# A change to a kernel

A Trainium2 kernel in raw Bass. Each change is traced through the code before it is run; then its result is given, and at the end why.

## The inputs

From the reference program:

~~~python
kernel_name = 'mk_pixart_seq_d1_seqx_r4_8f379d'
~~~

The reference program's inputs, by name, type and shape:

~~~text
x: float32 [8, 512, 256]
cond_1024: float32 [8, 256]
ctx_1024: float32 [8, 64, 256]
L0_xcond_ln_gamma: float32 [256]
L0_xcond_ln_beta: float32 [256]
L0_xcond_Wq: float32 [256, 256]
L0_xcond_Wk: float32 [256, 256]
L0_xcond_Wv: float32 [256, 256]
L0_xcond_router_W: float32 [768, 3]
L0_xcond_router_b: float32 [3]
L0_xcond_e_w1: float32 [3, 768, 512]
L0_xcond_e_b1: float32 [3, 512]
L0_xcond_e_w2: float32 [3, 512, 256]
L0_xcond_e_b2: float32 [3, 256]
L0_xcond_gate_w1: float32 [768, 256]
L0_xcond_gate_b1: float32 [256]
L0_xcond_gate_w2: float32 [256, 256]
L0_xcond_gate_b2: float32 [256]
L0_xcond_out_w: float32 [256, 256]
L0_xcond_out_b: float32 [256]
~~~

## The kernel

This version passes the check below. Parts that the changes do not touch are left out, as marked.

~~~python
from contextlib import ExitStack
import concourse.bass as bass
from concourse import mybir
F32 = mybir.dt.float32
F32R = mybir.dt.float32r
ALU = mybir.AluOpType
ACT = mybir.ActivationFunctionType
AX_X = mybir.AxisListType.X
PART = 128
LN_EPS = 1e-05
SPLIT_PASSES = ((0, 0), (0, 1), (1, 0))
HI, LO = 0, 1
def build(nc, x, cond, ctx, ln_gamma, ln_beta, Wq, Wk, Wv, router_W, router_b,
          e_w1, e_b1, e_w2, e_b2, gate_w1, gate_b1, gate_w2, gate_b2, out_w, out_b, out):
    B, T, H = x.shape
    NP = ctx.shape[1]
    E, _, R = e_w1.shape
    KC = H // PART
    NT = T // PART
    GB = H // PART
    EB = R // PART
    NB = GB + E * EB
    NCOL = NB * PART
    RP = 4
    TURN0 = 2
    NPAIR = B // 2
    assert 2 * NP == PART and B * NP == 512 and T == 512 and KC == 2
    FIRST = [0] + [GB + EB * e for e in range(E)]
    COUNT = [GB] + [EB] * E
    COLS = [slice(f * PART, (f + n) * PART) for f, n in zip(FIRST, COUNT)]
    NG = 1 + E
    GROUP_OF = [g for g in range(NG) for _ in range(COUNT[g])]
    STATS_SLOT = 7
    QUADS = 4
    QROWS = PART // QUADS
    assert QUADS * KC * QROWS == H
    LAG = 2
    SLOTS = B * NB
    EARLY = 2
    es = ExitStack()
    with es:
        def sb(name, shape, dt=F32):
            return es.enter_context(nc.sbuf_tensor(name, shape, dt))
        def sem(name):
            return es.enter_context(nc.semaphore(name))
        xn = sb("xn", [PART, NT, H])
        NJ = T // QROWS
        xq = sb("xq", [PART, NJ, H // QUADS])
        quad = sb("quad", [PART, NJ, H // QUADS])
        xhat0 = quad[:, :, :].rearrange("p j c -> p (j c)").rearrange("p (t h) -> p t h", t=NT)
        quad_blocks = quad[:, :, :].rearrange("p j (k a) -> p k j a", k=KC)
        xq_blocks = xq[:, :, :].rearrange("p j (k a) -> p k j a", k=KC)
        w1n = sb("w1n", [PART, 2, KC, NCOL], F32R)
        VCOL = RP + NCOL
        VCOLS = [slice(RP + c.start if g else 0, RP + c.stop) for g, c in enumerate(COLS)]
        vw_pair = sb("vw_pair", [PART, 2, VCOL], F32R)
        vw = sb("vw", [PART, 2, VCOL], F32R)
        w2 = sb("w2", [PART, 2, E * EB, H], F32R)
        gw2 = sb("gw2", [PART, 2, GB, H], F32R)
        SC = NP + RP
        qkr = sb("qkr", [PART, 2, KC, B, SC], F32R)
        HRING = 3
        h = sb("h", [PART, HRING, 2, T], F32R)
        warm = h[:, HRING - 1, LO, 0:2 * PART]
        hf = sb("hf", [PART, 2, T])
        nx = sb("nx", [PART, 2, 2, KC, T], F32R)
        nxf = sb("nxf", [PART, KC, T])
        nxf_blocks = nxf[:, :, :].rearrange("p k (j b) -> p k j b", b=QROWS)
        sm_d = sb("sm_d", [PART, NT, SC])
        sm_e = sb("sm_e", [PART, NT, SC])
        wcat = sb("wcat", [PART, NT, 2, NP], F32R)
        wT = sb("wT", [PART, 2, T], F32R)
        b2o = sb("b2o", [PART, KC, E])
        gb2_half = sb("gb2_half", [PART, KC])
# ... lines 75 to 81 stand in the diff
        router_rows = hf[0:RK, 0, PART:PART + E * PART]
        gw2_raw = hf[:, 1, :].rearrange("p (k n) -> p k n", k=GB)
        cols = sb("cols", [PART, NROWS])
        C_B1, C_GAMMA, C_BETA = 0, NB, NB + KC
        C_B2 = C_BETA + KC
        C_COND = C_B2 + E * KC
        C_GB2 = C_COND + B * KC
        C_OUTB = C_GB2 + KC
        zb = sb("zb", [PART, NB, B])
        wr = sb("wr", [PART, 3 * KC, RP])
        rb_bc = sb("rb_bc", [8, E])
        lb = sb("lb", [8, RP])
        lb_diag = sb("lb_diag", [8, B, RP])
        lb_bc = sb("lb_bc", [PART, B, RP])
        stats = sb("stats", [PART, NT, 6])
        mv = sb("mv", [PART, NT, 2])
        ve = sb("ve", [PART, NT])
        rstd = sb("rstd", [PART, NT])
        minus_half = sb("minus_half", [PART, NT])
        red = sb("red", [PART, 3, NT])
        red3 = sb("red3", [PART, 4, NT])
        lgn = sb("lgn", [PART, NT, RP])
        lg = sb("lg", [PART, NT, RP])
        lgd = sb("lgd", [PART, NT, RP])
        lge = sb("lge", [PART, NT, RP])
        ph = sb("ph", [PART, QROWS])
        phT = sb("phT", [PART, QROWS])
        ph_et = ph[:, 0:E * NT].rearrange("p (e t) -> p t e", t=NT)
        xhat_dram = nc.dram_tensor("xhat_dram", [T, H], F32, kind="Internal").ap()
        prob_dram = nc.dram_tensor("prob_dram", [E, T], F32, kind="Internal").ap()
        raw = ExitStack()
        w1v = raw.enter_context(nc.sbuf_tensor("w1v", [PART, KC, VCOL], F32))
        vT = raw.enter_context(nc.sbuf_tensor("vT", [PART, KC, B * NP], F32))
        STAGES = 3
        stage = raw.enter_context(nc.sbuf_tensor("stage", [PART, STAGES, KC, 512], F32))
# ... lines 117 to 128 left out
        p_bc = [work[:, 3072:3584], p_bc12[:, 0, :], p_bc12[:, 1, :]]
# ... lines 130 to 137 left out
        vT_lo = sb("vT_lo", [PART, KC, B * NP], F32R)
# ... lines 139 to 145 left out
        vT_hi = work_hi[:, KC * VGATE:KC * VGATE + KC * (B * NP - PART)] \
            .rearrange("p (k n) -> p k n", k=KC)
        VSPLITS = ("w1v1", "w1v2", "w1v3", "w1v0", "vT")
        VSPLIT = {n: i + 1 for i, n in enumerate(VSPLITS)}
        bank = [es.enter_context(nc.psum_tensor(f"bank{i}", [PART, 512], F32)) for i in range(8)]
# ... lines 151 to 154 left out
        ZB, AB, MB = (0, 1, 2), (3, 4, 5), (6, 7)
        s_x = sem("s_x")
        s_xhw, s_xhr, s_turn, s_xq = (sem(n) for n in ("s_xhw", "s_xhr", "s_turn", "s_xq"))
        s_pw, s_pbc, s_phc = sem("s_pw"), sem("s_pbc"), sem("s_phc")
        s_rows, s_ctx, s_wk, s_wq, s_wv = (sem(n) for n in ("s_rows", "s_ctx", "s_wk", "s_wq", "s_wv"))
        s_wr, s_ow, s_owq, s_gw2 = (sem(n) for n in ("s_wr", "s_ow", "s_owq", "s_gw2"))
        s_w1v = [sem(f"s_w1v{c}") for c in range(NG)]
        s_stage = [sem(f"s_stage{i}") for i in range(STAGES)]
        s_dup = [sem(f"s_dup{c}") for c in range(NG)]
        s_out = sem("s_out")
        s_pool0 = sem("s_pool0")
        s_prep = sem("s_prep")
        s_warm = sem("s_warm")
        s_pv = sem("s_pv")
        s_pa = sem("s_pa")
        s_w1hi, s_w1lo = sem("s_w1hi"), sem("s_w1lo")
        s_gwhi, s_gwlo = sem("s_gwhi"), sem("s_gwlo")
        s_zbc = sem("s_zbc")
        s_zb = sem("s_zb")
        s_b2p, s_b2o = sem("s_b2p"), sem("s_b2o")
        s_vwp, s_phi, s_plo = sem("s_vwp"), sem("s_phi"), sem("s_plo")
        s_vhi, s_vlo = sem("s_vhi"), sem("s_vlo")
        s_ewT, s_ewc = sem("s_ewT"), sem("s_ewc")
        s_fold, s_fhi, s_flo = sem("s_fold"), sem("s_fhi"), sem("s_flo")
        s_ve, s_rstd, s_xhat = sem("s_ve"), sem("s_rstd"), sem("s_xhat")
# ... lines 180 to 185 stand in the diff
        s_h = sem("s_h")
        s_hlo = sem("s_hlo")
        s_w2 = sem("s_w2")
        s_acc = sem("s_acc")
        s_comb = sem("s_comb")
        s_tg = sem("s_tg")
        s_gate, s_tgp, s_pair, s_base = (sem(n) for n in ("s_gate", "s_tgp", "s_pair", "s_base"))
        s_y, s_yq, s_xb = sem("s_y"), sem("s_yq"), sem("s_xb")
        s_o = sem("s_o")
        s_vc = sem("s_vc")
        blk = es.enter_context(nc.Block())
        staged = [("n", 0), ("c", 0), ("n", 1), ("c", 1), ("w2", 0), ("n", 2), ("c", 2), ("w2", 1),
                  ("n", 3), ("c", 3), ("w2", 2)]
        assert NG == 4
        def stage_of(kind, g):
            u = staged.index((kind, g))
            transfers = sum(QUADS if k == "n" else 1 for k, _ in staged[u % STAGES:u + 1:STAGES])
            return u % STAGES, (s_stage[u % STAGES], 16 * transfers)
        FIRST_PLAN = {2: ["vwp2", "ewT0", "split2"], 3: ["fold0"], 4: ["zb2"], 5: ["ewT1"],
                      6: ["xT", "split3"], 7: ["fold1"], 8: ["vwp3", "zb3", "vsplit1"], 9: ["ewT2", "vsplit2"], 10: ["sc"],
                      11: ["fold2", "vsplit3"], 12: ["wt", "vsplit0"], 13: ["lg"]}
        SECOND_PLAN = {0: ["vsplit4"], 3: ["nx", "vwp0"], 4: ["vwp1"], 5: ["sc"], 7: ["vwp2"], 8: ["wt"], 10: ["lg"],
                       11: ["vwp3"]}
        EVEN_PLAN = {1: ["nx"], 5: ["sc"], 8: ["wt"], 10: ["lg"]}
        ODD_PLAN = {1: ["nx"],2: ["vwp0"],3: ["vwp1"],  5: ["sc"],  7: ["vwp2"],8: ["wt"], 10: ["lg"], 11: ["vwp3"]}
        def plan(engine, b, j, when):
            nxt = b + 1
            at = FIRST_PLAN if b == 0 else SECOND_PLAN if b == 1 else ODD_PLAN if b % 2 == 1 else EVEN_PLAN
            steps = []
            for now in at.get(j, ()) if nxt < B else ():
                name = now.rstrip("0123456789")
                n = int(now[len(name):] or 0)
                args, pre, post = {
                    "xT": ((nxt,), {"act": ["nx_hi"], "dve": ["nx_full", "nx_lo"]}, {}),
                    "nx": ((nxt,), {"act": ["nx_hi"], "dve": ["nx_lo"]}, {}),
                    "sc": ((nxt,), {"act": ["cross", "exp"], "dve": ["score_max"]}, {"dve": ["weights"]}),
                    "wt": ((nxt,), {"act": ["wT_copy"]}, {}),
                    "lg": ((nxt,), {"act": ["exp_router"], "dve": ["router_max"]}, {"dve": ["router_prob"]}),
                    "vwp": (((b + 1) // 2, n), {"act": ["pair_hi"], "dve": ["pair_lo"]}, {}),
                    "ewT": ((n,), {"act": ["ew_copy"]}, {}),
                    "fold": ((n,), {"act": ["fold_hi"], "dve": ["fold_lo"]}, {}),
                    "zb": ((n,), {"dve": ["z_bias"]}, {}),
                    "split": ((n,), {}, {"act": ["w1_hi"], "dve": ["w1_lo"]}),
                    "vsplit": ((n,), {}, {"act": ["v_hi"], "dve": ["v_lo"]}),
                }[name]
                if engine == "pe":
                    steps += [(name, *args)] if when == "pre" and "split" not in name and name != "nx" else []
                else:
# ... lines 234 to 239 stand in the diff
                if b == 0 and j in (1, 2):
                    steps.append(("stats" if j == 1 else "normalise", 1))
                if b >= 1 and j == 3:
                    steps.append(("y_turn", b - 1))
                if b + 2 < B and j in (STATS_SLOT, STATS_SLOT + 2):
                    steps.append(("stats" if j == STATS_SLOT else "normalise", b + 2))
                if 1 <= b < B - 2 and j == NB - 1:
                    steps.append(("x_turn", b + 2))
                if b == 1 and j == 2:
                    steps.append(("x_turn", 2))
            return steps
        def run_plan(steps, engine, b, j, when):
            for name, *args in plan(engine, b, j, when):
                steps[name](*args)
        PREP = {n: i + 1 for i, n in enumerate(
            ("wkT", "wqT", "gT", "pT0", "pT1", "qk0", "cols", "qk1", "lb", "vT0", "lb_bc", "vT1"))}
        PV = {n: i + 1 for i, n in enumerate(("wkT", "pT0", "cols", "qk0", "lb", "qk1", "lb_bc"))}
        PA = {n: i + 1 for i, n in enumerate(("wqT", "gT", "pT1", "qk0", "qk1", "vT0", "vT1"))}
        def score_parts(half):
            return bank[MB[half]][:, 0:4 * SC].rearrange("p (t a n) -> p t a n", t=2, a=2)
        def quad_rows(v):
            return v.rearrange("(q k a) -> k q a", k=KC, a=QROWS)
        def quad_cols(m):
            return m.rearrange("p (q k a) -> p k q a", k=KC, a=QROWS)
        small = {"gate_b1": (C_B1, gate_b1.rearrange("(r c) -> r c", c=PART)),
# ... lines 265 to 277 left out
        def load_rows(eng, name):
            first, src = small[name]
            dst = rows[first:first + src.shape[0], :]
# ... lines 281 to 283 left out
        def quad_view(tokens, q):
            cols = slice(q * (H // QUADS), (q + 1) * (H // QUADS))
            return tokens.rearrange("(j b) h -> b j h", b=QROWS)[:, :, cols]
        def half_tokens(m):
            return slice(m * NJ // KC, (m + 1) * NJ // KC)
# ... lines 289 to 291 left out
        def _(sp):
# ... lines 293 to 317 left out
            def store_p(b):
# ... lines 319 to 322 left out
                for q in range(QUADS):
                    part = slice(q * QROWS, (q + 1) * QROWS)
                    sp.dma_start(rows_et[:, part], phT[q * QROWS:q * QROWS + E * NT, :]).then_inc(s_pw, 16)
            def load_p(b):
# ... lines 327 to 332 left out
                sp.dma_start(p_bc12[:, :, :].rearrange("p e t -> p (e t)"),
                             prob_dram[1:E].rearrange("e t -> (e t)").partition_broadcast(PART)).then_inc(s_pbc, 16)
            def first_layer(g, part):
                w = gate_w1 if g == 0 else e_w1[g - 1]
                return w[part * H:(part + 1) * H, :]
            def square(w):
                return w.rearrange("(k p) n -> p k n", p=PART)
            def load_w1v(g):
                sp.dma_start(w1v[:, :, RP + COLS[g].start:RP + COLS[g].stop], square(first_layer(g, 1))).then_inc(s_w1v[g], 16)
# ... lines 342 to 365 left out
            def load_vw(b, g):
                sp.wait_ge(s_plo, NG * (b // 2) + g + 1)
                sp.wait_ge(s_phi, NG * (b // 2) + g + 1)
                if b >= 1:
                    sp.wait_ge(s_z, NB * (b - 1) + FIRST[g] + COUNT[g])
                r = NP * (b % 2)
                for half in range(2):
                    sp.dma_start(vw[NP * half:NP * (half + 1), :, VCOLS[g]].bitcast(F32),
                                 vw_pair[r:r + NP, :, VCOLS[g]].bitcast(F32)).then_inc(s_dup[g], 16)
# ... lines 375 to 439 left out
        def _(pe):
            readers = {}
            def take(i, last_reader=None):
                if i in readers:
                    pe.wait_ge(*readers[i])
                readers[i] = last_reader
                return bank[i]
            def split_product(dst, pairs, first=True, last=True):
                n = len(pairs) * len(SPLIT_PASSES)
                i = 0
                for lhs, rhs in pairs:
                    for a, c in SPLIT_PASSES:
                        mm = pe.matmul(dst, lhs(a), rhs(c), start=first and i == 0, stop=last and i == n - 1)
                        i += 1
                return mm
            def x_transpose(b):
                pe.wait_ge(s_xhat, b + 1)
                for k in range(KC):
                    dst = take(MB[k], (s_nf, KC * b + k + 1))
                    for t in range(NT):
                        mm = pe.transpose(dst[:, t * PART:(t + 1) * PART], xhat0[:, t, k * PART:(k + 1) * PART],
                                          ident[:, :])
                mm.then_inc(s_xT, 1)
            def nx_lhs(b, k, t):
                return lambda part: nx[:, b % 2, part, k, t * PART:(t + 1) * PART]
            def scores(b):
                pe.wait_ge(s_nlo, KC * (b + 1))
                pe.wait_ge(s_nhi, KC * (b + 1))
                for t in range(NT):
                    if t % 2 == 0:
                        dst = take(MB[t // 2], (s_s, 2 * b + t // 2 + 1))
                    o = dst[:, (t % 2) * 2 * SC:(t % 2 + 1) * 2 * SC]
                    for k in range(KC):
                        pe.matmul(o, nx_lhs(b, k, t)(HI), qkr[:, :, k, b, :], start=k == 0, stop=False,
                                  skip_group_check=True)
                        mm = pe.matmul(o[:, 0:SC], nx_lhs(b, k, t)(LO), qkr[:, HI, k, b, :], start=False,
                                       stop=k == KC - 1, skip_group_check=True)
                mm.then_inc(s_sc, 1)
            def w_transpose(b):
# ... lines 479 to 481 left out
                dst = take(MB[1], (s_wT, b + 1))
                for t in range(NT):
                    mm = pe.transpose(dst[:, t * PART:(t + 1) * PART].bitcast(F32R),
                                      wcat[:, t, :, :].rearrange("p a n -> p (a n)"), ident_r[:, :])
                mm.then_inc(s_wt, 1)
            def logits(b):
                pe.wait_ge(s_wT, b + 1)
                pe.wait_ge(s_dup[0], 32 * (b + 1))
                dst = take(MB[1], (s_lgin, b + 1))
                for t in range(NT):
                    mm = pe.matmul(dst[:, 2 * t * RP:2 * (t + 1) * RP], wT[:, b % 2, t * PART:(t + 1) * PART],
                                   vw[:, :, 0:RP], start=True, stop=True)
                mm.then_inc(s_lg, 1)
            def pair_product(pair, g):
                pe.wait_ge(s_w1v[g], 16)
                done = (s_plo, NG * pair + g + 1)
                dst = take((PAIR_BANK if pair else FIRST_PAIR_BANK)[g], done)
# ... lines 499 to 501 left out
                if pair == 0:
                    for k in range(KC):
                        mm = pe.matmul(dst[:, 0:n], vT[:, k, 0:PART], w1v[:, k, VCOLS[g]],
                                       start=k == 0, stop=k == KC - 1)
                else:
# ... lines 507 to 510 left out
                    first = (pair - 1) * PART
                    v = (vT_hi[:, :, first:first + PART], vT_lo[:, :, PART + first:2 * PART + first])
                    w = (w1v_hi[g], w1v_lo[:, :, VCOLS[g]])
                    mm = split_product(dst[:, 0:n], [(lambda part, k=k: v[part][:, k, :],
                                                      lambda part, k=k: w[part][:, k, :]) for k in range(KC)])
                mm.then_inc(s_vwp, 1)
            def w2_transpose(e):
# ... lines 518 to 520 left out
                for k in range(KC):
                    dst = take(MB[k], (s_ewc, KC * e + k + 1))
                    for i in range(EB):
                        mm = pe.transpose(dst[:, i * PART:(i + 1) * PART], raw[:, i, k * PART:(k + 1) * PART],
                                          ident[:, :])
                mm.then_inc(s_ewT, 1)
            def w2_fold(e):
                pe.wait_ge(s_ewc, KC * (e + 1))
                pe.wait_ge(s_owq, KC)
                for i in range(EB):
                    if i % 2 == 0:
                        dst = take(MB[i // 2], (s_flo, 2 * e + i // 2 + 1))
                    for k in range(KC):
                        mm = pe.matmul(dst[:, (i % 2) * H:(i % 2 + 1) * H], ewT[:, k, i * PART:(i + 1) * PART],
                                       ow_raw[:, k, :], start=k == 0, stop=k == KC - 1)
                    if i % 2 == 1:
                        mm.then_inc(s_fold, 1)
            def anchor_product(g):
                i, arrived = stage_of("c", g)
                pe.wait_ge(*arrived)
                dst = take(ZBIAS_BANK[g], (s_zb, g + 1))
                for c in range(COUNT[g]):
                    for k in range(KC):
                        mm = pe.matmul(dst[:, c * B:(c + 1) * B], stage[:, i, k, c * PART:(c + 1) * PART],
                                       cols[:, C_COND + k:C_COND + B * KC:KC], start=k == 0, stop=k == KC - 1)
                mm.then_inc(s_zbc, 1)
            def b2_product():
                pe.wait_ge(s_owq, KC)
                pe.wait_ge(s_pv, PV["cols"])
                dst = take(B2_BANK, (s_b2o, 1))
                for m in range(KC):
                    for k in range(KC):
                        mm = pe.matmul(dst[:, m * E:(m + 1) * E], ow_raw[:, k, m * PART:(m + 1) * PART],
                                       cols[:, C_B2 + k:C_B2 + E * KC:KC], start=k == 0, stop=k == KC - 1)
                mm.then_inc(s_b2p, 1)
            steps = {"xT": x_transpose, "sc": scores, "wt": w_transpose, "lg": logits, "vwp": pair_product,
                     "ewT": w2_transpose, "fold": w2_fold, "zb": anchor_product}
            done = 0
            def prep(name, mm):
                nonlocal done
                done += 1
                assert PREP[name] == done
                mm.then_inc(s_prep, 1)
            def product(name, i, reader, lhs, rhs, n=B * NP, m=PART):
                dst = take(i, reader)
                for k in range(KC):
                    mm = pe.matmul(dst[0:m, 0:n], lhs(k), rhs(k), start=k == 0, stop=k == KC - 1)
                prep(name, mm)
            def turn(name, i, reader, raw):
                dst = take(i, reader)
                for j in range(KC):
                    for k in range(KC):
                        mm = pe.transpose(dst[:, j * H + k * PART:j * H + (k + 1) * PART],
                                          raw[:, k, j * PART:(j + 1) * PART], ident[:, :])
                prep(name, mm)
            def keep_busy(n):
                for _ in range(n):
                    pe.matmul(bank[7][:, 0:2 * PART], warm[:, 0:PART], warm, start=True, stop=True)
# ... lines 579 to 582 left out
            turn("wkT", 0, (s_pv, PV["wkT"]), wk_raw)
# ... lines 584 to 586 left out
            pe.wait_ge(s_pv, PV["wkT"])
            pe.wait_ge(s_pa, PA["wqT"])
            dst = take(4, (s_pa, PA["gT"]))
            for j in range(KC):
                for k in range(KC):
                    mm = pe.matmul(dst[:, j * H:(j + 1) * H], wkT[:, k, j * PART:(j + 1) * PART], wqT[:, k, :],
                                   start=k == 0, stop=k == KC - 1)
            prep("gT", mm)
            pe.wait_ge(s_ctx, 16)
            for k in range(KC):
                dst = take(2 + k, (s_pv, PV["pT0"]) if k == 0 else (s_pa, PA["pT1"]))
                for t in range(4):
                    mm = pe.transpose(dst[:, t * PART:(t + 1) * PART], ctx_raw[:, t, k * PART:(k + 1) * PART],
                                      ident[:, :])
                prep(f"pT{k}", mm)
            keep_busy(4)
            def keys(i):
                product(f"qk{i}", i, (s_pv, PV[f"qk{i}"]),
                        lambda j: gT[:, j, i * PART:(i + 1) * PART], lambda j: pT[:, j, :])
            def values(j):
                product(f"vT{j}", 2 + j, (s_pa, PA[f"vT{j}"]), lambda k: wv_raw[:, k, j * PART:(j + 1) * PART],
                        lambda k: pT[:, k, :])
            pe.wait_ge(s_pa, PA["gT"])
            pe.wait_ge(s_pv, PV["pT0"])
            pe.wait_ge(s_pa, PA["pT1"])
            keys(0)
            pe.wait_ge(s_rows, 16 * ROW_LOADS)
            dst = take(5, (s_pv, PV["cols"]))
            pe.transpose(dst[:, 0:NROWS], rows, ident[0:NROWS, 0:NROWS])
            for e in range(E):
                mm = pe.transpose(dst[:, NROWS + e * RK:NROWS + (e + 1) * RK], router_rows[:, e:E * PART:E],
                                  ident[0:RK, 0:RK])
            prep("cols", mm)
            keys(1)
            x_transpose(0)
            pe.wait_ge(s_pv, PV["cols"])
            product("lb", 5, (s_pv, PV["lb"]), lambda k: cols[:, C_COND + k:C_COND + B * KC:KC],
                    lambda k: wr[:, 2 * KC + k, :], n=RP, m=B)
# ... lines 625 to 631 stand in the diff
            pe.wait_ge(s_pool0, 7)
            scores(0)
            anchor_product(0)
            pe.wait_ge(s_pa, PA["vT1"])
            pair_product(0, 0)
            pair_product(0, 1)
            def first_layer_nx(s):
                b, j = divmod(s, NB)
                g = GROUP_OF[j]
                if b == 0 and j == FIRST[g]:
                    pe.wait_ge(s_w1hi, g + 1)
                    pe.wait_ge(s_w1lo, g + 1)
                if j == 0:
                    pe.wait_ge(s_nlo, KC * (b + 1))
                    pe.wait_ge(s_nhi, KC * (b + 1))
# ... lines 647 to 663 stand in the diff
                g = GROUP_OF[j]
                c = j - FIRST[g]
                pe.wait_ge(s_hlo, s + 1)
                if b == 0 and g == 0 and c == 0:
                    pe.wait_ge(s_gwhi, GB)
                    pe.wait_ge(s_gwlo, GB)
                if b == 0 and g > 0 and c % 2 == 0:
                    pe.wait_ge(s_flo, 2 * (g - 1) + c // 2 + 1)
                    pe.wait_ge(s_fhi, 2 * (g - 1) + c // 2 + 1)
                for m in range(KC):
                    u = 2 * (NG * b + g) + m
                    if c == 0:
                        take(AB[u % 3], (s_tg, 2 * b + m + 1) if g == 0 else (s_comb, 2 * (E * b + g - 1) + m + 1))
                    o = bank[AB[u % 3]][:, :]
                    half = slice(m * PART, (m + 1) * PART)
                    for i, (w, a) in enumerate(SPLIT_PASSES):
                        lhs = gw2[:, w, c, half] if g == 0 else w2[:, w, j - GB, half]
                        mm = pe.matmul(o, lhs, h[:, s % HRING, a, :], start=c == 0 and i == 0,
                                       stop=c == COUNT[g] - 1 and i == 2)
                    if m == 0 and c == COUNT[g] - 1:
                        mm.then_inc(s_acc, 1)
                if c == COUNT[g] - 1:
                    mm.then_inc(s_acc, 1)
                else:
                    mm.then_inc(s_w2, 1)
            first_layer_nx(0)
            w_transpose(0)
            first_layer_nx(1)
            anchor_product(1)
            b2_product()
            logits(0)
            for s in range(SLOTS + LAG):
                b, j = divmod(s, NB)
                if s < SLOTS:
# ... lines 698 to 703 stand in the diff
                        first_layer_evidence(s)
                if s >= LAG:
                    second_layer(s - LAG)
        def h_free(eng, s):
            b, j = divmod(s, NB)
            g = GROUP_OF[j]
            if j == FIRST[g] + COUNT[g] - 1:
                eng.wait_ge(s_acc, 2 * (NG * b + g + 1))
            else:
                eng.wait_ge(s_w2, s + 1 - (NG * b + g))
        @blk.scalar
        def _(act):
            for name in small:
                load_rows(act, name)
            load_router(act)
            def nx_hi(b):
                for k in range(KC):
                    act.wait_ge(s_nf, KC * b + k + 1)
                    if b >= 2 and k == 0:
                        act.wait_ge(s_z, NB * (b - 1))
                    act.copy(nx[:, b % 2, HI, k, :], nxf[:, k, :]).then_inc(s_nhi, 1)
            def cross(b):
                act.wait_ge(s_sc, b + 1)
                if b >= 1:
                    act.wait_ge(s_wc, b)
                for half in range(2):
                    act.copy(sm_e[:, 2 * half:2 * half + 2, :], score_parts(half)[:, :, 1, :]).then_inc(s_cross, 1)
            def exp(b):
                act.wait_ge(s_d, b + 1)
                act.activation(sm_e[:, :, 0:NP], sm_d[:, :, 0:NP], ACT.Exp, scale=H ** -0.5).then_inc(s_e, 1)
            def wT_copy(b):
                act.wait_ge(s_wt, b + 1)
# ... lines 736 to 741 stand in the diff
            def pair_hi(pair, g):
                act.wait_ge(s_vwp, NG * pair + g + 1)
                if pair >= 1:
                    act.wait_ge(s_dup[g], 32 * 2 * pair)
                src = bank[(PAIR_BANK if pair else FIRST_PAIR_BANK)[g]]
                act.copy(vw_pair[:, HI, VCOLS[g]], src[:, 0:VCOLS[g].stop - VCOLS[g].start]).then_inc(s_phi, 1)
            def ew_copy(e):
                act.wait_ge(s_ewT, e + 1)
                if e >= 1:
                    act.wait_ge(s_fold, 2 * e)
                for k in range(KC):
                    act.copy(ewT[:, k, :], bank[MB[k]][:, :]).then_inc(s_ewc, 1)
            def fold_hi(e):
                for i in range(2):
                    act.wait_ge(s_fold, 2 * e + i + 1)
                    act.copy(w2[:, HI, e * EB + 2 * i:e * EB + 2 * i + 2, :].rearrange("p i h -> p (i h)"),
                             bank[MB[i]][:, :]).then_inc(s_fhi, 1)
            def gate_tanh(b):
                if b == 0:
                    act.wait_ge(s_b2o, 1)
                else:
                    act.wait_ge(s_base, KC * b)
                for m in range(KC):
                    u = 2 * NG * b + m
                    act.wait_ge(s_acc, u + 1)
                    act.activation(tg[:, m, :], bank[AB[u % 3]][:, :], ACT.Tanh, scale=0.5,
                                   bias=gb2_half[:, m:m + 1]).then_inc(s_tg, 1)
            def gate_factor(b):
                for m in range(KC):
                    act.wait_ge(s_tg, KC * b + m + 1)
                    act.activation(tg[:, m, :], tg[:, m, :], ACT.Copy, bias=1.0).then_inc(s_gate, 1)
            def w1_hi(g):
                i, arrived = stage_of("n", g)
                act.wait_ge(*arrived)
                act.copy(w1n[:, HI, :, COLS[g]], stage[:, i, :, 0:COUNT[g] * PART]).then_inc(s_w1hi, 1)
            def v_hi(n):
                if n == NG:
                    act.copy(vT_hi, vT[:, :, PART:]).then_inc(s_vhi, 1)
                    return
                if n == 0:
                    act.wait_ge(s_fold, 2 * E)
                else:
# ... lines 784 to 790 stand in the diff
                act.wait_ge(s_prep, PREP[name])
                act.copy(dst, bank[i][:, :]).then_inc(s_pa, 1)
            def keys_hi(i):
                act.wait_ge(s_prep, PREP[f"qk{i}"])
                act.copy(qkr[:, HI, i, :, 0:NP], bank[i][:, :].rearrange("p (b n) -> p b n", b=B)).then_inc(s_pa, 1)
            prep("wqT", wqT.rearrange("p k n -> p (k n)"), 1)
            act.wait_ge(s_prep, PREP["gT"])
            for j in range(KC):
                ins = act.copy(gT[:, j, :].rearrange("p (k q a) -> p k q a", k=KC, a=QROWS),
                               quad_cols(bank[4][:, j * H:(j + 1) * H]))
            ins.then_inc(s_pa, 1)
            prep("pT1", pT[:, 1, :], 3)
            keys_hi(0)
            keys_hi(1)
            nx_hi(0)
            prep("vT0", vT[:, 0, :], 2)
            w1_hi(0)
            prep("vT1", vT[:, 1, :], 3)
            cross(0)
            pair_hi(0, 0)
            exp(0)
            pair_hi(0, 1)
            w1_hi(1)
            wT_copy(0)
            act.wait_ge(s_gw2, 16)
            for k in range(GB):
                act.copy(gw2[:, HI, k, :].rearrange("p (m q a) -> p m q a", m=KC, a=QROWS), quad_cols(gw2_raw[:, k, :]))\
                   .then_inc(s_gwhi, 1)
            exp_router(0)
            for s in range(SLOTS):
                b, j = divmod(s, NB)
                run_plan(steps, "act", b, j, "pre")
                if b == 0 and j == FIRST[GROUP_OF[j]]:
                    act.wait_ge(s_zb, GROUP_OF[j] + 1)
                if s == 1:
                    act.wait_ge(s_gwlo, GB)
                act.wait_ge(s_z, s + 1)
                if s >= 2:
                    act.wait_ge(s_hlo, s - 1)
                z = bank[ZB[s % 3]][:, :]
                act.activation(hf[:, s % 2, :], z, ACT.Silu, bias=zb[:, j, b:b + 1]).then_inc(s_h, 1)
                if s >= HRING:
                    h_free(act, s - HRING)
                act.activation(h[:, s % HRING, HI, :], z, ACT.Silu, bias=zb[:, j, b:b + 1]).then_inc(s_h, 1)
                run_plan(steps, "act", b, j, "post")
# ... lines 836 to 841 left out
        def _(dve):
# ... lines 843 to 873 left out
            def nx_full(b):
# ... lines 875 to 878 left out
                for k in range(KC):
                    affine(b, k, bank[MB[k]][:, :])
# ... lines 881 to 891 left out
            def nx_lo(b):
                if b >= 2:
                    dve.wait_ge(s_z, NB * (b - 1))
                for k in range(KC):
                    dve.wait_ge(s_nhi, KC * b + k + 1)
                    dve.tensor_tensor(nx[:, b % 2, LO, k, :], nxf[:, k, :],
                                      nx[:, b % 2, HI, k, :].bitcast(F32), ALU.subtract).then_inc(s_nlo, 1)
            def over_last(v, n):
                return v.unsqueeze(2).broadcast_to([PART, NT, n])
            def score_max(b):
# ... lines 902 to 904 left out
                for half in range(2):
                    dve.wait_ge(s_cross, 2 * b + half + 1)
                    tiles = slice(2 * half, 2 * half + 2)
                    dve.tensor_tensor(sm_d[:, tiles, :], score_parts(half)[:, :, 0, :], sm_e[:, tiles, :],
                                      ALU.add).then_inc(s_s, 1)
                dve.wait_ge(s_s, 2 * b + 2)
                s = sm_d[:, :, 0:NP]
                dve.tensor_reduce(red[:, 0, :], s, AX_X, ALU.max).then_inc(s_max, 1)
                bias = lb_bc[:, b, :].unsqueeze(1).broadcast_to([PART, NT, RP])
                if b >= 1:
                    dve.wait_ge(s_lgin, b)
                dve.tensor_tensor(lgn[:, :, :], sm_d[:, :, NP:SC], bias, ALU.add).then_inc(s_lgn, 1)
                dve.wait_ge(s_max, b + 1)
                dve.tensor_tensor(s, s, over_last(red[:, 0, :], NP), ALU.subtract).then_inc(s_d, 1)
            def weights(b):
                dve.wait_ge(s_e, b + 1)
                link(dve.tensor_reduce(red[:, 1, :], sm_e[:, :, 0:NP], AX_X, ALU.add))
                link(dve.reciprocal(red[:, 2, :], red[:, 1, :]))
                link(dve.tensor_tensor(sm_d[:, :, 0:NP], sm_e[:, :, 0:NP], over_last(red[:, 2, :], NP), ALU.mult))
                if b >= 1:
                    dve.wait_ge(s_wt, b)
                link(dve.tensor_copy(wcat[:, :, HI, :], sm_d[:, :, 0:NP]))
                dve.tensor_tensor(wcat[:, :, LO, :], sm_d[:, :, 0:NP], wcat[:, :, HI, :].bitcast(F32),
                                  ALU.subtract).then_inc(s_wc, 1)
            def router_max(b):
                dve.wait_ge(s_lg, b + 1)
                dve.wait_ge(s_lgn, b + 1)
                src = bank[MB[1]][:, 0:NT * 2 * RP].rearrange("p (t a c) -> p t a c", t=NT, a=2)
                link(dve.tensor_tensor(lgn[:, :, :], src[:, :, LO, :], lgn[:, :, :], ALU.add))
                dve.tensor_tensor(lg[:, :, :], src[:, :, HI, :], lgn[:, :, :], ALU.add).then_inc(s_lgin, 1)
# ... lines 935 to 950 left out
            def pair_lo(pair, g):
                dve.wait_ge(s_phi, NG * pair + g + 1)
                src = bank[(PAIR_BANK if pair else FIRST_PAIR_BANK)[g]]
                dve.tensor_tensor(vw_pair[:, LO, VCOLS[g]], src[:, 0:VCOLS[g].stop - VCOLS[g].start],
                                  vw_pair[:, HI, VCOLS[g]].bitcast(F32), ALU.subtract).then_inc(s_plo, 1)
            def fold_lo(e):
                for i in range(2):
                    dve.wait_ge(s_fhi, 2 * e + i + 1)
                    blocks = slice(e * EB + 2 * i, e * EB + 2 * i + 2)
                    dve.tensor_tensor(w2[:, LO, blocks, :].rearrange("p i h -> p (i h)"), bank[MB[i]][:, :],
                                      w2[:, HI, blocks, :].rearrange("p i h -> p (i h)").bitcast(F32),
                                      ALU.subtract).then_inc(s_flo, 1)
            def w1_lo(g):
                i, _ = stage_of("n", g)
                dve.wait_ge(s_w1hi, g + 1)
                dve.tensor_tensor(w1n[:, LO, :, COLS[g]], stage[:, i, :, 0:COUNT[g] * PART],
                                  w1n[:, HI, :, COLS[g]].bitcast(F32), ALU.subtract).then_inc(s_w1lo, 1)
            def z_bias(g):
                blocks = slice(FIRST[g], FIRST[g] + COUNT[g])
                dve.wait_ge(s_zbc, g + 1)
                dve.tensor_tensor(zb[:, blocks, :],
                                  bank[ZBIAS_BANK[g]][:, 0:COUNT[g] * B].rearrange("p (j b) -> p j b", b=B),
                                  cols[:, C_B1 + FIRST[g]:C_B1 + FIRST[g] + COUNT[g]].unsqueeze(2)
                                  .broadcast_to([PART, COUNT[g], B]), ALU.add).then_inc(s_zb, 1)
            def b2_out():
                dve.tensor_scalar(gb2_half[:, :], cols[:, C_GB2:C_GB2 + KC], 0.5, None, ALU.mult)
                dve.wait_ge(s_b2p, 1)
                dve.tensor_tensor(b2o[:, :, :], bank[B2_BANK][:, 0:KC * E].rearrange("p (m e) -> p m e", e=E),
# ... lines 979 to 981 left out
                name = "vT" if n == NG else f"w1v{n}"
                dve.wait_ge(s_vhi, VSPLIT[name])
                if n == NG:
                    src, lo, hi = vT[:, :, PART:], vT_lo[:, :, PART:], vT_hi
                else:
                    dve.wait_ge(s_vwp, n + 1)
                    src, lo, hi = w1v[:, :, VCOLS[n]], w1v_lo[:, :, VCOLS[n]], w1v_hi[n]
                dve.tensor_tensor(lo, src, hi.bitcast(F32), ALU.subtract).then_inc(s_vlo, 1)
            steps = {"v_lo": v_lo, "stats": stats_of, "normalise": normalise, "nx_full": nx_full, "x_turn": x_turn, "y_turn": y_turn,
                     "nx_lo": nx_lo,
                     "score_max": score_max, "weights": weights, "router_max": router_max,
                     "router_prob": router_prob, "pair_lo": pair_lo, "fold_lo": fold_lo, "w1_lo": w1_lo,
                     "z_bias": z_bias}
            done = 0
            def prep(name, ins):
                nonlocal done
                done += 1
                assert PV[name] == done
                ins.then_inc(s_pv, 1)
            def prep_copy(name, dst, i, n=512):
                dve.wait_ge(s_prep, PREP[name])
                prep(name, dve.tensor_copy(dst, bank[i][:, 0:n]))
            def keys_lo(i):
                dve.wait_ge(s_pa, PA[f"qk{i}"])
                src = bank[i][:, :].rearrange("p (b n) -> p b n", b=B)
# ... lines 1007 to 1013 stand in the diff
            prep_copy("pT0", pT[:, 0, :], 2)
            stats_of(0)
            dve.wait_ge(s_prep, PREP["cols"])
            dve.wait_ge(s_pool0, 3)
            dve.tensor_copy(cols[:, :], bank[5][:, 0:NROWS])
            prep("cols", dve.tensor_copy(wr[:, :, 0:E],
                                         bank[5][:, NROWS:NROWS + E * RK].rearrange("p (e k) -> p k e", k=RK)))
            normalise(0)
            keys_lo(0)
            dve.wait_ge(s_pv, PV["cols"])
            nx_full(0)
            dve.wait_ge(s_wr, 16)
            dve.wait_ge(s_prep, PREP["lb"])
            link(dve.tensor_tensor(lb[:, 0:E], bank[5][0:8, 0:E], rb_bc[:, :], ALU.add))
            dve.wait_ge(s_pool0, 2)
            prep("lb", dve.tensor_tensor(lb_diag[:, :, :], ident[0:8, 0:B].unsqueeze(2).broadcast_to([8, B, RP]),
                                         lb[:, :].unsqueeze(1).broadcast_to([8, B, RP]), ALU.mult))
            keys_lo(1)
            nx_lo(0)
            prep_copy("lb_bc", lb_bc[:, :, :].rearrange("p b c -> p (b c)"), 5, B * RP)
            w1_lo(0)
            dve.wait_ge(s_pv, PV["lb_bc"])
            score_max(0)
            pair_lo(0, 0)
            weights(0)
# ... lines 1039 to 1044 left out
            for k in range(GB):
                dve.wait_ge(s_gwhi, k + 1)
                hi, lo = (gw2[:, part, k, :].rearrange("p (m q a) -> p m q a", m=KC, a=QROWS) for part in (HI, LO))
                dve.tensor_tensor(lo, quad_cols(gw2_raw[:, k, :]), hi.bitcast(F32), ALU.subtract).then_inc(s_gwlo, 1)
            router_prob(0)
            def expert(b, g, m, dst, weight):
                u = 2 * (NG * b + g) + m
                dve.wait_ge(s_acc, u + 1)
                dve.scalar_tensor_tensor(dst[:, m, :], bank[AB[u % 3]][:, :], b2o[:, m, g - 1:g], weight,
# ... lines 1054 to 1093 left out
            for s in range(SLOTS + LAG):
                b, j = divmod(s, NB)
                if s < SLOTS:
                    run_plan(steps, "dve", b, j, "pre")
                    dve.wait_ge(s_h, 2 * (s + 1))
                    if s >= HRING:
                        h_free(dve, s - HRING)
                    dve.tensor_tensor(h[:, s % HRING, LO, :], hf[:, s % 2, :],
                                      h[:, s % HRING, HI, :].bitcast(F32), ALU.subtract).then_inc(s_hlo, 1)
                if s >= LAG:
                    b2, j2 = divmod(s - LAG, NB)
                    g = GROUP_OF[j2]
                    if j2 == FIRST[g] + COUNT[g] - 1:
# ... lines 1107 to 1121 left out
                if s < SLOTS:
                    run_plan(steps, "dve", b, j, "post")
        @blk.gpsimd
        def _(pool):
# ... lines 1126 to 1159 left out
            pool.wait_ge(s_pv, PV["cols"])
            pool.tensor_copy(w1v[:, :, 0:RP], wr[:, KC:2 * KC, :]).then_inc(s_pool0, 1)
            wr_nx = wr[:, 0:KC, :].unsqueeze(2).broadcast_to([PART, KC, B, RP])
            pool.tensor_copy(qkr[:, HI, :, :, NP:SC], wr_nx).then_inc(s_pool0, 1)
            pool.wait_ge(s_pool0, 6)
            pool.tensor_tensor(qkr[:, LO, :, :, NP:SC], wr_nx, qkr[:, HI, :, :, NP:SC].bitcast(F32),
                               ALU.subtract).then_inc(s_pool0, 1)
            pool.wait_ge(s_pv, PV["lb_bc"])
# ... lines 1168 to 1186 left out
def kernel(**inputs):
# ... lines 1188 to 1193 left out
    for name in _INS:
        a = _np.ascontiguousarray(inputs[name])
        arrays[f"in_{name}_dram"] = a
        args.append(nc.dram_tensor(f"in_{name}_dram", a.shape, _mybir.dt.from_np(a.dtype), kind="ExternalInput").ap())
    shape = tuple(inputs["x"].shape)
    args.append(nc.dram_tensor("out_0_dram", shape, _mybir.dt.float32, kind="ExternalOutput").ap())
# ... lines 1200 to 1202 left out
~~~

## The check

Each version is built for the chip and then run in the instruction-level simulator with its race detector on. The run must end, and the outputs must be finite and agree with the reference within bounds. A version can fail by a data race, a semaphore race, a deadlock, NaN or inf, wrong values, a read of memory that it has not written, or a refusal by the build. The simulator fills memory that was never written with NaN and refuses most reads of bytes that still belong to an earlier tile.

## Change 1, to the kernel above

~~~diff
--- before.py
+++ after.py
@@ -75,7 +75,8 @@
         p_bc12 = sb("p_bc12", [PART, E - 1, T])
         ident = sb("ident", [PART, PART])
         ident_r = sb("ident_r", [PART, PART], F32R)
-        ones8 = sb("ones8", [8, PART])
+        w_low = sb("w_low", [PART, T], F32R)
+        ones8 = p_bc12[0:8, 0, 0:PART]
         NROWS = NB + 4 * KC + E * KC + B * KC
         rows = hf[0:NROWS, 0, 0:PART]
         RK = 3 * KC
@@ -180,6 +181,7 @@
         s_xT, s_nf, s_nhi, s_nlo = sem("s_xT"), sem("s_nf"), sem("s_nhi"), sem("s_nlo")
         s_sc, s_d, s_e, s_wc, s_wt, s_wT = (sem(n) for n in ("s_sc", "s_d", "s_e", "s_wc", "s_wt", "s_wT"))
         s_lg, s_lgin, s_d3, s_e3, s_ph = (sem(n) for n in ("s_lg", "s_lgin", "s_d3", "s_e3", "s_ph"))
+        s_wlow = sem("s_wlow")
         s_cross, s_s = sem("s_cross"), sem("s_s")
         s_max, s_lgn = sem("s_max"), sem("s_lgn")
         s_z = sem("s_z")
@@ -234,6 +236,8 @@
                     steps += [(f, *args) for f in (pre if when == "pre" else post).get(engine, [])]
             if when == "post" and engine == "act" and j == GB + LAG - 1:
                 steps.append(("gate_tanh", b))
+            if when == "pre" and engine == "act" and j == NB - 1 and nxt < B:
+                steps.append(("lower_weights", nxt))
             if when == "post" and engine == "act" and j == GB + LAG:
                 steps.append(("gate_factor", b))
             if when == "post" and engine == "dve":
@@ -625,7 +629,7 @@
             pe.wait_ge(s_wv, 16)
             values(0)
             pe.wait_ge(s_pv, PV["lb"])
-            prep("lb_bc", pe.matmul(take(5, (s_pv, PV["lb_bc"]))[:, 0:B * RP], ones8[:, :],
+            prep("lb_bc", pe.matmul(take(5, (s_pv, PV["lb_bc"]))[:, 0:B * RP], ones8,
                                     lb_diag[:, :, :].rearrange("p b c -> p (b c)"), start=True, stop=True))
             values(1)
             pe.wait_ge(s_pv, PV["qk1"])
@@ -647,17 +651,31 @@
                 dst = (bank[ZB[s % 3]] if s >= 3 else take(ZB[s % 3]))[:, :]
                 block = slice(j * PART, (j + 1) * PART)
                 split_product(dst, [(lambda part, k=k: w1n[:, part, k, block],
-                                     lambda part, k=k: nx[:, b % 2, part, k, :]) for k in range(KC)], last=False)
+                                     lambda part, k=k: nx[:, b % 2, part, k, :]) for k in range(KC)],
+                                   first=b == 0, last=False)
+            def evidence_low(s):
+                b, j = divmod(s, NB)
+                if j == 0:
+                    pe.wait_ge(s_wT, b + 1)
+                    pe.wait_ge(s_wlow, 16 * b)
+                if j == FIRST[GROUP_OF[j]]:
+                    pe.wait_ge(s_dup[GROUP_OF[j]], 32 * (b + 1))
+                pe.wait_ge(s_h, 2 * (s - 1))
+                rows = slice(0, NP), slice(NP, PART)
+                for i, w in enumerate((wT[:, b % 2, :], w_low)):
+                    block = slice(RP + (j + i) * PART, RP + (j + i + 1) * PART)
+                    pe.matmul(bank[ZB[(s + i) % 3]][:, :], vw[rows[i], LO, block], w[rows[i], :],
+                              start=True, stop=False)
             def first_layer_evidence(s):
                 b, j = divmod(s, NB)
                 g = GROUP_OF[j]
-                if j == 0:
-                    pe.wait_ge(s_wT, b + 1)
-                if j == FIRST[g]:
-                    pe.wait_ge(s_dup[g], 32 * (b + 1))
-                for part in (HI, LO):
+                if b == 0 and j == 0:
+                    pe.wait_ge(s_wT, 1)
+                if b == 0 and j == FIRST[g]:
+                    pe.wait_ge(s_dup[g], 32)
+                for part in (HI, LO) if b == 0 else (HI,):
                     mm = pe.matmul(bank[ZB[s % 3]][:, :], vw[:, part, RP + j * PART:RP + (j + 1) * PART],
-                                   wT[:, b % 2, :], start=False, stop=part == LO)
+                                   wT[:, b % 2, :], start=False, stop=part == LO or b >= 1)
                 mm.then_inc(s_z, 1)
             def second_layer(s):
                 b, j = divmod(s, NB)
@@ -698,6 +716,8 @@
                     if s == 0:
                         first_layer_evidence(s)
                     run_plan(steps, "pe", b, j, "pre")
+                    if b >= 1 and j % 2 == 0:
+                        evidence_low(s)
                     if s >= EARLY:
                         first_layer_nx(s)
                     if s > 0:
@@ -736,6 +756,10 @@
                 if b >= 2:
                     act.wait_ge(s_z, NB * (b - 1))
                 act.copy(wT[:, b % 2, :], bank[MB[1]][:, :]).then_inc(s_wT, 1)
+            def lower_weights(b):
+                act.wait_ge(s_wT, b + 1)
+                act.wait_ge(s_z, NB * b - 1)
+                act.dma_start(w_low[NP:PART, :].bitcast(F32), wT[0:NP, b % 2, :].bitcast(F32)).then_inc(s_wlow, 16)
             def exp_router(b):
                 act.wait_ge(s_d3, b + 1)
                 act.activation(lge[:, :, 0:E], lgd[:, :, 0:E], ACT.Exp).then_inc(s_e3, 1)
@@ -784,7 +808,7 @@
                     act.wait_ge(*{("n", 3): (s_w1lo, NG), ("c", 3): (s_zbc, NG), ("w2", 2): (s_ewT, E)}[
                         [p for i, p in enumerate(staged) if i % STAGES == HI_STAGE[n]][-1]])
                 act.copy(w1v_hi[n], w1v[:, :, VCOLS[n]]).then_inc(s_vhi, 1)
-            steps = {"v_hi": v_hi, "nx_hi": nx_hi, "cross": cross, "exp": exp, "wT_copy": wT_copy, "exp_router": exp_router,
+            steps = {"lower_weights": lower_weights, "v_hi": v_hi, "nx_hi": nx_hi, "cross": cross, "exp": exp, "wT_copy": wT_copy, "exp_router": exp_router,
                      "pair_hi": pair_hi, "ew_copy": ew_copy, "fold_hi": fold_hi, "gate_tanh": gate_tanh, "gate_factor": gate_factor,
                      "w1_hi": w1_hi}
             def prep(name, dst, i):
@@ -1007,7 +1031,7 @@
                 prep(f"qk{i}", dve.tensor_tensor(qkr[:, LO, i, :, 0:NP], src, qkr[:, HI, i, :, 0:NP].bitcast(F32),
                                                  ALU.subtract))
             dve.memset(warm.bitcast(F32), 0.0).then_inc(s_warm, 1)
-            dve.memset(ones8[:, :], 1.0)
+            dve.memset(ones8, 1.0)
             dve.memset(ph[:, :], 0.0)
             link(dve.memset(lb[:, :], 0.0))
             prep_copy("wkT", wkT.rearrange("p k n -> p (k n)"), 0)
~~~

### Trace

1. Hunks in order.
- New `w_low` [128, 512] F32R; `ones8` becomes a view of `p_bc12[0:8, 0, 0:128]`.
- New semaphore `s_wlow`.
- `plan`: act step `lower_weights(nxt)`, "pre", at j = NB−1.
- The `lb_bc` matmul reads the view.
- `first_layer_nx` gets `first=b == 0`; new `evidence_low` writes banks ZB[s%3] and ZB[(s+1)%3] and reads `vw` LO, `wT`, `w_low`; `first_layer_evidence` drops LO and its waits for b ≥ 1.
- PE loop calls `evidence_low` for b ≥ 1, even j.
- `lower_weights`: ACT-queue DMA `wT[0:64]` → `w_low[64:128]`.
- `steps` entry; memset on the view.

2. Constants. NP = 64, B = 8, T = 512, KC = GB = 2, E = 3. `fold_hi` covers two pairs of blocks, so EB = 4 and NB = 14. FIRST = [0, 2, 6, 10], COUNT = [2, 4, 4, 4], SLOTS = 112. All FIRST are even, so blocks j and j+1 (j even) share a group, and one `s_dup` wait covers both. The last block slice ends at RP + 14·128 = VCOL, in bounds.

3. Arithmetic. `wcat` is (a n), so `wT` rows 0:64 hold weight HI and rows 64:128 weight LO. `load_vw` puts the same 64 rows into both halves of `vw`. The old code sums vw_HI·(w_hi+w_lo) + vw_LO·(w_hi+w_lo). The new code has block j: `vw[0:64, LO]`·`wT[0:64]`, and block j+1: `vw[64:128, LO]`·`w_low[64:128]`, which is w_hi. Only LO·LO is dropped, the term that `SPLIT_PASSES` omits as well.

4. Accumulation flags. s = 14 (b=1, j=0): start=True into banks ZB[2] = 2 and ZB[0] = 0, all 128 partitions, 512 columns. `first_layer_nx(14)` adds into bank 2 with start False, and the evidence HI matmul stops. At s = 15, nx adds into bank 0, opened at s = 14. The Trainium skill, "PSUM — Partial Sum Buffer", states that a first matmul clears bits only in its own bank. Pre steps at odd j run between the opening and the adding; `PAIR_BANK` is left out, and the printed takers at b ≥ 1 use MB. The two row tiles write different banks, as the same page requires. The second is followed by a full-height matmul into the first's bank, and "TensorE: Matmul & The Clock Gate" states that matmuls start and end in program order.

5. Do the banks get overwritten under a reader? Bank (s+1)%3 was last read by the two Silu of slot s−2, after which s_h = 2(s−1). Bank s%3 belongs to slot s−3, needing 2(s−2). `pe.wait_ge(s_h, 2 * (s - 1))` covers both: s = 14 waits 26 (slots 0..12), s = 110 waits 218 (slots 0..108). ACT can reach these values, since slot s−2 needs s_z ≥ s−1 and `h_free(s−5)`, both issued earlier on PE.

6. Is `w_low` written before it is read? At b=0, j=13, `lower_weights(1)` waits s_wT ≥ 2 (`wT_copy(1)`, plan j=12) and s_z ≥ 13, then s_wlow reaches 16. PE at s = 14 waits 16·1. For b = 7 it waits 112, with seven DMAs issued (nxt = 1..7). Only rows 64:128 are read, the rows written.

7. Overwrite of `w_low` under its last reader? Batch 1's last read is `evidence_low(26)`. `lower_weights(2)` waits s_z ≥ 27, the increment on slot 26's evidence matmul, which follows it on PE. For b=7 the wait is 97, slot 96 = 6·14+12. Each wait matches its reader exactly.

8. Semaphore race on `s_wlow`? DMA b+1 is issued only after s_z ≥ 14(b+1)−1, which PE reaches after passing the wait for 16·b. One DMA is in flight at a time, and each wait is for a full 16.

9. Overwrite of `wT` under the DMA read? DMA b reads slot b%2, next written by `wT_copy(b+2)` after s_z ≥ 14(b+1). PE gave those increments after waiting s_wlow ≥ 16b, so completion is ordered through that chain.

10. Overwrite of `vw` under the new reads? `load_vw(b, g)` waits s_z ≥ 14(b−1)+FIRST+COUNT, the group's last slot, later than its `evidence_low`. The removed waits (`s_wT`, `s_dup`) reappear in `evidence_low` at the same j, ahead of nx. PE now waits for `s_dup[0]` at s = 14 before nx; `logits(1)` at j=13 already waited for 64.

11. Deadlock at ACT j=13? The waits s_wT ≥ nxt+1 and s_z ≥ 14·nxt−1 are weaker than those that follow: the slot itself waits s_z ≥ s+1. No cycle forms.

12. The `ones8` alias. The writer is the DVE memset, the reader is the `lb_bc` matmul after s_pv ≥ PV["lb"]. The next writer is the `load_p` DMA into `p_bc12`. Its waits are left out. It reads `prob_dram`, which depends on `router_prob(0)`, downstream of `score_max(0)` and `dve.wait_ge(s_pv, PV["lb_bc"])`, which follows the matmul's completion. Any wait on the store carries that order. The Pool lines after `pool.wait_ge(s_pv, PV["lb_bc"])` also come later. Other earlier users of `p_bc12` do not appear in the printed lines.

13. Operand legality. `w_low` is F32R, written through `bitcast(F32)` on both sides, so no cast and HWDGE from ACT is allowed. Lhs and rhs both start at partition 0 or both at 64, matching the tile position rule. The Trainium skill does not say whether F32R with 64 rows at offset 64 is accepted; `w_low` is passed as `w[rows[i], :]`, a valid slice.

14. Space. Growth is +2048 − 512 = 1536 bytes per partition. Printed tensors in bytes: xn, xq, quad 12288; w1n 28672; vw_pair and vw 28736; w2 24576; gw2 4096; qkr 8704; h 12288; hf 4096; nx 16384; nxf 4096; sm_d, sm_e 2176; wcat 2048; wT 4096; p_bc12 4096; ident pair 1024; w_low 2048; w1v 14368; vT 4096; stage 12288; vT_lo 4096. These sum to 194272, plus about 2 KiB of small tensors. `work`, `w1v_lo`, `tg` and others are declared in left-out lines and may be aliases, so the total against roughly 208 KiB cannot be formed.

15. Weighing. No printed line gives a race, a deadlock or a wrong sum. The riskiest new access is the early start=True write into bank (s+1)%3, closed by `pe.wait_ge(s_h, 2 * (s - 1))`, then the `w_low` overwrite, closed by `act.wait_ge(s_z, NB * b - 1)`. Open risks lie in unseen matter: SBUF space, acceptance of half-height F32R matmuls, and the banks in `PAIR_BANK`. The version is expected to pass.

Verdict before the run: it passes the check (chance of passing: 70 in 100).

### Result

The version passed the check. It also gave the right result on a Trainium2 chip.

## Why change 1 passed

A near version failed with a data race:

~~~text
PsumBankConflict: PSUM bank conflict (core 0): PE WRITE(bank0) and the earlier PE WRITE(bank0) both use PSUM bank 0, partitions 0-31, and nothing orders them: the earlier instruction is PE instruction #395 and engine PE is only synchronized with PE instructions through #377. PSUM collision: two Tensor Engine matmuls from different row tiles (stationary operands at SBUF partitions 64 and 0, tiling mode 64x128) write the same PSUM bank quadrant (partitions 0-127 and 0-127) without ordering. The PE array runs different row tiles of one tiling mode concurrently; on trn2 this is NRT error 1004 (PSUM_COLLISION) at 4 or more fp32 columns per matmul and silently wrong sums at 1-2 columns.
[cut]
~~~

From that version to this one (the hunks that bear on the fault; 2 others are left out):

~~~diff
--- before.py
+++ after.py
@@ -665,25 +663,18 @@
                 pe.wait_ge(s_h, 2 * (s - 1))
                 rows = slice(0, NP), slice(NP, PART)
-                def part_product(i, half, part, moving, start=False):
+                for i, w in enumerate((wT[:, b % 2, :], w_low)):
                     block = slice(RP + (j + i) * PART, RP + (j + i + 1) * PART)
-                    pe.matmul(bank[ZB[(s + i) % 3]][:, :], vw[rows[half], part, block], moving[rows[half], :],
-                              start=start, stop=False, skip_group_check=True)
-                w = wT[:, b % 2, :]
-                part_product(0, 0, HI, w, start=True)
-                part_product(1, 1, LO, w_low, start=True)
-                part_product(0, 0, LO, w)
-                part_product(1, 1, HI, w)
-                part_product(1, 0, HI, w)
-                part_product(0, 1, HI, w)
+                    pe.matmul(bank[ZB[(s + i) % 3]][:, :], vw[rows[i], LO, block], w[rows[i], :],
+                              start=True, stop=False)
             def first_layer_evidence(s):
                 b, j = divmod(s, NB)
                 g = GROUP_OF[j]
-                if j == 0:
-                    pe.wait_ge(s_wT, b + 1)
-                if j == FIRST[g]:
-                    pe.wait_ge(s_dup[g], 32 * (b + 1))
-                for part in (HI, LO):
+                if b == 0 and j == 0:
+                    pe.wait_ge(s_wT, 1)
+                if b == 0 and j == FIRST[g]:
+                    pe.wait_ge(s_dup[g], 32)
+                for part in (HI, LO) if b == 0 else (HI,):
                     mm = pe.matmul(bank[ZB[s % 3]][:, :], vw[:, part, RP + j * PART:RP + (j + 1) * PART],
-                                   wT[:, b % 2, :], start=False, stop=part == LO)
+                                   wT[:, b % 2, :], start=False, stop=part == LO or b >= 1)
                 mm.then_inc(s_z, 1)
             def second_layer(s):
~~~

The weak spot is the pair of half-height matmuls in `evidence_low`. The message and the Trainium skill, "PSUM — Partial Sum Buffer", state the same rule: TensorE writes from different row tiles of one tiling mode into one bank × quadrant collide unless software orders them, so queue order is not enough.

The passing loop ties row tile and bank to one index: `vw[rows[i], LO, block]` writes `bank[ZB[(s + i) % 3]]`. At s = 14, rows 0:64 write bank 2 and rows 64:128 write bank 0. The HI product stays full height, `vw[:, part, ...]`.

A bank does change row tile between calls: bank 2 takes rows 64:128 at s = 16. There `pe.wait_ge(s_h, 2 * (s - 1))` waits for 30, which includes the Silu of slot 14. That Silu waited for s_z ≥ 15, given by a matmul that ends after `evidence_low(14)`.

The near version indexed bank and half separately. `part_product(1, 1, HI, w)` and `part_product(1, 0, HI, w)` both write `ZB[(s + 1) % 3]`, bank 0 at s = 14, from partitions 64 and 0 with no wait between them. That matches "stationary operands at SBUF partitions 64 and 0". The later write is likely `part_product(1, 0, HI, w)`; the earlier is likely one of the two half-1 products into that bank. That version on a chip: not run.

The trace in hindsight. Step 4 decided it: "The two row tiles write different banks". It did not follow a bank changing row tile between calls; the `s_h` wait, checked in step 5 only against the Silu reads, closes that too. Step 15 did not list the row-tile collision among the riskiest accesses.

Step 4 rested on the left-out `PAIR_BANK`, step 12 on the left-out waits of `load_p`, step 14 on left-out declarations; its sum of 194272 recounts correctly. The result settles the open doubts: the space fits, the 64-row F32R matmuls build and gave the right result on the chip, and no conflict was reported for `PAIR_BANK` or the `ones8` view.

To carry over. When a matmul is split into half-height row tiles, list for each PSUM bank which stationary start partitions write it, within one call and across calls. Any two different row tiles of one tiling mode writing the same bank × quadrant need a semaphore chain or an explicit drain between them.
